# A change to a kernel

A Trainium2 kernel in Tile for eight cores. Each change is traced through the code before it is run; then its result is given, and at the end why.

## The inputs

From the reference program:

~~~python
kernel_name = 'mk_vit_tower_cls_d1_tok_img768_r4_23d01a'
~~~

The reference program's inputs, by name, type and shape, before any split over the cores:

~~~text
x: bfloat16 [64, 3, 112, 112]
cls_tok: bfloat16 [1, 1, 192]
L0_tok_W: bfloat16 [3840, 192]
L0_tok_b: bfloat16 [192]
L0_tok_gamma: bfloat16 [192]
L0_tok_beta: bfloat16 [192]
L0_attn_Wq: bfloat16 [192, 96]
L0_attn_Wk: bfloat16 [192, 96]
L0_attn_Wv: bfloat16 [192, 192]
L0_attn_Wgk1: bfloat16 [192, 16]
L0_attn_Wgk2: bfloat16 [16, 96]
L0_attn_bgk2: bfloat16 [96]
L0_attn_Wg: bfloat16 [192, 192]
L0_attn_o_norm_w: bfloat16 [16]
L0_attn_Wo: bfloat16 [192, 192]
L0_ffn_f_know: bfloat16 [128, 192, 128]
L0_ffn_r_know: bfloat16 [128, 128, 192]
L0_ffn_W_fk: bfloat16 [192, 64]
L0_ffn_b_fk: bfloat16 [64]
L0_ffn_W_rk: bfloat16 [192, 64]
L0_ffn_b_rk: bfloat16 [64]
L0_ffn_emb_fk: bfloat16 [128, 64]
L0_ffn_emb_rk: bfloat16 [128, 64]
~~~

## The kernel

This version passes the check below.

~~~python
import numpy as np
import concourse.bass as bass
import concourse.tile as tile
from concourse import mybir
F32 = mybir.dt.float32
F16 = mybir.dt.float16
B16 = mybir.dt.bfloat16
I32 = mybir.dt.int32
U16 = mybir.dt.uint16
U32 = mybir.dt.uint32
ALU = mybir.AluOpType
ACT = mybir.ActivationFunctionType
AX = mybir.AxisListType
EPS = 1e-5
CAP = 32
NB = 48
NH = 24
MAIN = 128 * CAP
SLOTS = MAIN + NB * 32
NQ = SLOTS // 64
GAP = 64
OVER = MAIN + GAP
TABLE = SLOTS + GAP
WS = 0.45
TW = 112
def input_shard_spec():
    return {"x": (("core_a", "core_b", "hbm"), None, None, None)}
def bc(ap, shape, *axes):
    for a in axes:
        ap = ap.unsqueeze(a)
    return ap.to_broadcast(list(shape))
class K:
    pass
def constants(tc, nc, k, pool):
    p = np.arange(128)
    t_in = p % 64
    valid = t_in < 50
    cm = ((t_in[:, None] <= np.arange(50)[None, :]) & valid[:, None]).astype(np.float32)
    m4 = (p[:, None] % 32 // 8 == np.arange(4)[None, :]).astype(np.float32)
    m4 = np.repeat(m4[:, :, None], 50, axis=2).reshape(128, 200)
    rst = np.ones((128, 400), np.float32)
    rst[:, ::50] = 0.0
    tri = (p[:, None] < p[None, :]).astype(np.float32)
    trs = tri * valid[:, None]
    vld = np.repeat(valid[:, None], 128, axis=1)
    tid = np.where(valid[:, None], 100 * np.arange(4)[None, :] + 50 * (p[:, None] // 64) + t_in[:, None] + 1, 0)
    tid = np.repeat(tid, 4, axis=1)
    crow = np.tile(CAP * np.arange(128) - 8192, 4)[None, :].repeat(128, axis=0)
    selw = np.zeros((128, 4, 128))
    for h in range(4):
        for m in range(128):
            selw[16 * h + m % 16, h, m] = 1.0
    bi = np.broadcast_to(np.arange(NB, dtype=np.float32), (128, NB))
    selg = np.zeros((128, 7, 128))
    for g in range(7):
        for m in range(128):
            c = m % 16
            q = 16 * g + c if g < 3 else 16 * g + 16 + c if g < 6 else (48, 49, 112, 113)[c % 4]
            selg[q, g, m] = 1.0
    lmask = ((t_in >= 1) & (t_in < 50)).astype(np.float32)
    c = np.arange(TW)
    hc, tc_ = np.where(c < 96, c // 48, (c - 96) // 2), np.where(c < 96, c % 48, 48 + c % 2)
    tokf = np.where(c < 100, 50 * hc + tc_ + 1, -1000)[None, :] + 100 * np.arange(4)[:, None]
    tokf = np.tile(tokf.reshape(1, -1), (128, 1))
    tokr = np.tile(np.arange(1, 401), (128, 1))
    cols = np.stack([lmask, MAIN - CAP - CAP * p, p.astype(np.float32), np.ones(128), np.full(128, EPS), np.full(128, 16 * EPS)], 1)
    def pack(name, parts, np_dt, dt, eng):
        arr = np.ascontiguousarray(np.concatenate([a for _, a in parts], 1).astype(np_dt))
        src = nc.inline_tensor(arr, name=name)
        t = pool.tile([128, arr.shape[1]], dt, name="c_" + name)
        eng.dma_start(out=t[:], in_=src[:, :])
        o = 0
        for nm, a in parts:
            setattr(k, nm, t[:, o:o + a.shape[1]])
            o += a.shape[1]
    parts16 = [("if16", np.eye(128)), ("cm", cm), ("m4", m4), ("rst", rst), ("tid", tid), ("tri", tri),
               ("trs", trs + 8192 * np.eye(128)), ("vld", vld), ("ones", np.ones((128, 128))), ("crow", crow), ("iq", np.tile(np.arange(NQ), (128, 1))),
               ("selw", selw.reshape(128, -1)), ("selg", selg.reshape(128, -1)), ("tokf", tokf), ("tokr", tokr)]
    k.load_cf16 = lambda: pack("cf16", parts16, np.float16, F16, nc.scalar)
    pack("cf32", [("if32", np.eye(128)), ("cols", cols), ("bi", bi), ("thr", np.tile(CAP * np.arange(128) + CAP - 0.5, (128, 1)))], np.float32, F32, nc.gpsimd)
    k.eps = {EPS: k.cols[:, 4:5], 16 * EPS: k.cols[:, 5:6]}
    k.lmask, k.dcol, k.pid, k.one = (k.cols[:, i:i + 1] for i in range(4))
SHIFT = [(0, 0), (-1, -1), (-1, 1), (1, -1), (1, 1)]
def load_front(tc, nc, k, ins, front, early):
    x, W = ins["x"], ins["L0_tok_W"]
    k.XT = front.tile([108, 56, 106], B16, name="XT")
    k.wg = [front.tile([108, 9, 192], B16, name=f"wg{g}") for g in range(5)]
    v = k.XT[:].rearrange("p (b i) q -> p b i q", i=7)
    nc.vector.memset(v[:, :, :, 0:1], 0.0)
    nc.vector.memset(v[:, :, :, 104:106], 0.0)
    nc.vector.memset(v[:, :, 0, :], 0.0)
    nc.vector.memset(v[:, :, 6, :], 0.0)
    load_first(tc, nc, k, ins, early)
    for g in range(5):
        (nc.vector if g < 3 else nc.gpsimd).memset(k.wg[g][:], 0.0)
    Wv = W[:, :].rearrange("(g c py px) e -> g py c (px e)", g=5, c=3, py=16)
    xv = x[:, :, :, :].rearrange("b c (i py) q -> py c b i q", py=16)
    engs = [nc.sync, nc.scalar]
    def load_x(images, queues):
        for b in images:
            for half in range(2):
                q0, j0, p0 = (0, 1, 0) if half == 0 else (8, 0, 54)
                queues[half].dma_start(out=v[p0 + 3:p0 + 51, b, :, j0:j0 + 104], in_=xv[:, :, b, :, q0:q0 + 104])
    load_x((0, 1, 2, 3), engs)
    for g in (0, 3, 1, 4, 2):
        dy, dx = SHIFT[g]
        lo = -dx - -1
        for half in range(2):
            a, b = (lo, 9) if half == 0 else (9, lo + 16)
            p0 = 54 * half + 3 * (1 - dy)
            m0 = a - 9 * half
            engs[half].dma_start(out=k.wg[g][p0:p0 + 48, m0:m0 + b - a, :].rearrange("p m e -> p (m e)"),
                                 in_=Wv[g][:, :, (a - lo) * 192:(b - lo) * 192])
    load_x((4, 5), engs)
    load_x((6, 7), (nc.gpsimd, nc.gpsimd))
    k.load_cf16()
    for b in (0, 4):
        for half in range(2):
            p0 = 54 * half
            bs = slice(b, b + 4)
            r3 = lambda ap: ap.rearrange("p b i q -> p b (i q)")
            e0, e1 = (nc.gpsimd, nc.gpsimd) if b == 0 else (nc.sync, nc.sync)
            e0.dma_start(out=r3(v[p0:p0 + 3, bs, 1:7, :]), in_=r3(v[p0 + 48:p0 + 51, bs, 0:6, :]))
            e1.dma_start(out=r3(v[p0 + 51:p0 + 54, bs, 0:6, :]), in_=r3(v[p0 + 3:p0 + 6, bs, 1:7, :]))
    load_weights(tc, nc, k, ins, early)
    load_router(tc, nc, k, ins, early)
def load_first(tc, nc, k, ins, pool):
    k.tokb = pool.tile([96, 2], F32, name="tokb")
    nc.gpsimd.dma_start(out=k.tokb[:], in_=ins["L0_tok_b"][:].rearrange("(h p) -> p h", p=96))
def load_router(tc, nc, k, ins, pool):
    def w(name, shape, dt=B16):
        return pool.tile(list(shape), dt, name=name)
    k.Wrb = w("Wrb", [96, 2, 128])
    k.embb = w("embb", [128, 128])
    k.rb = w("rb", [128, 1], F32)
    for i, nm in enumerate(("fk", "rk")):
        nc.gpsimd.dma_start(out=k.embb[:, 64 * i:64 * i + 64], in_=ins["L0_ffn_emb_" + nm][:, :])
        nc.gpsimd.dma_start(out=k.Wrb[:, :, 64 * i:64 * i + 64], in_=ins["L0_ffn_W_" + nm][:, :].rearrange("(p j) s -> p j s", j=2))
        nc.gpsimd.dma_start(out=k.rb[64 * i:64 * i + 64], in_=ins["L0_ffn_b_" + nm][:].unsqueeze(1))
def load_weights(tc, nc, k, ins, pool):
    def w(name, shape, dt=B16):
        return pool.tile(list(shape), dt, name=name)
    k.gam = w("gam", [128, 192])
    k.bet = w("bet", [128, 192])
    nc.vector.memset(k.bet[:], 0.0)
    nc.sync.dma_start(out=k.gam[:], in_=ins["L0_tok_gamma"][:].unsqueeze(0).to_broadcast([128, 192]))
    for half in range(2):
        nc.scalar.dma_start(out=k.bet[64 * half + 1:64 * half + 50], in_=ins["L0_tok_beta"][:].unsqueeze(0).to_broadcast([49, 192]))
        nc.scalar.dma_start(out=k.bet[64 * half:64 * half + 1], in_=ins["cls_tok"][:, 0, :])
    k.nbg = w("nbg", [96, 1], F32)
    nc.gpsimd.dma_start(out=k.nbg[:], in_=ins["L0_attn_bgk2"][:].unsqueeze(1))
    k.onw = w("onw", [96, 1], F32)
    nc.gpsimd.dma_start(out=k.onw[:], in_=ins["L0_attn_o_norm_w"][:].unsqueeze(0).to_broadcast([6, 16]))
    def mat(eng, nm, key, n):
        t = w(nm, [96, 2, n])
        eng.dma_start(out=t[:], in_=ins[key][:, :].rearrange("(h p) n -> p h n", p=96))
        return t
    k.Wg1 = mat(nc.sync, "Wg1", "L0_attn_Wgk1", 16)
    k.Wg2 = w("Wg2", [16, 96])
    nc.scalar.dma_start(out=k.Wg2[:], in_=ins["L0_attn_Wgk2"][:, :])
    k.Wq, k.Wk = mat(nc.sync, "Wq", "L0_attn_Wq", 96), mat(nc.scalar, "Wk", "L0_attn_Wk", 96)
    k.Wvg = w("Wvg", [96, 2, 384])
    for i, key in enumerate(("L0_attn_Wv", "L0_attn_Wg")):
        (nc.sync, nc.scalar)[i].dma_start(out=k.Wvg[:, :, 192 * i:192 * i + 192], in_=ins[key][:, :].rearrange("(h p) n -> p h n", p=96))
    k.Wob = mat(nc.sync, "Wo", "L0_attn_Wo", 192)
    k.Wo = w("Wo2", [96, 2, 192], F16)
def load_experts(tc, nc, k, ins, pool):
    k.Fall = pool.tile([128, 128 * 256], B16, name="F")
    k.F = k.Fall[0:96].rearrange("p (n c) -> p n c", n=128)
    fv = ins["L0_ffn_f_know"][:, :, :].rearrange("n (p j) r -> p n (j r)", j=2)
    k.R = pool.tile([128, 128 * 192 + 64], B16, name="R")
    rv = ins["L0_ffn_r_know"][:, :, :].rearrange("n r d -> r n d")
    for q in range(4):
        nc.sync.dma_start(out=k.F[:, 32 * q:32 * q + 32, :], in_=fv[:, 32 * q:32 * q + 32, :])
    nc.gpsimd.memset(k.R[:, 128 * 192:], 0.0)
    for q in range(4):
        nc.sync.dma_start(out=k.R[:, 32 * q * 192:(32 * q + 32) * 192].rearrange("p (n d) -> p n d", d=192),
                          in_=rv[:, 32 * q:32 * q + 32, :])
class Psum:
    def __init__(self, mm, ls):
        self.rings = {"mm": mm, "ls": ls}
    def mm(self):
        return self.rings["mm"].tile([128, 512], F32, name="mm")
    def ls(self):
        return self.rings["ls"].tile([128, 512], F32, name="ls")
def pair_stats(nc, k, sm, srcs, tag):
    mv = sm.tile([128, 2, 2], F32, name="mv" + tag)
    for i in range(2):
        st = sm.tile([128, 6], F32, name=f"st{tag}{i}")
        nc.vector.bn_stats(st[:], srcs[i])
        nc.vector.bn_aggr(mv[:, i], st[:])
    return mv, rstd(nc, k, sm, mv[:, :, 1], EPS, tag)
def rstd(nc, k, sm, var, eps, tag):
    r = sm.tile([128, var.shape[-1]], F32, name="r" + tag)
    nc.scalar.activation(r[:], var, ACT.Ln, bias=k.eps[eps])
    nc.scalar.activation(r[:], r[:], ACT.Exp, scale=-0.5)
    return r
def embed_weights(tc, nc, k, work):
    s1 = work.tile([108, 9 * 192], F16, name="s1")
    s2 = work.tile([108, 9 * 192], F16, name="s2")
    k.we = work.tile([108, 9, 192], F16, name="we")
    f = lambda t: t[:].rearrange("p m e -> p (m e)")
    nc.vector.tensor_tensor(s1[:], f(k.wg[0]), f(k.wg[3]), op=ALU.add)
    nc.vector.tensor_tensor(s2[:], f(k.wg[1]), f(k.wg[4]), op=ALU.add)
    nc.vector.tensor_tensor(s1[:], s1[:], s2[:], op=ALU.add)
    nc.vector.tensor_tensor(f(k.we), s1[:], f(k.wg[2]), op=ALU.add)
    k.tokT = work.tile([96, 2, 512], F32, name="tokT")
    nc.gpsimd.memset(k.tokT[:].rearrange("p h (b t) -> p (h b) t", t=64)[:, :, 0:1], 0.0)
    nc.gpsimd.memset(k.tokT[:].rearrange("p h (b t) -> p (h b) t", t=64)[:, :, 50:64], 0.0)
def embed(tc, nc, k, work, P, A):
    tv = k.tokT[:].rearrange("p h (b t) -> p h b t", t=64)
    for h in range(2):
        pc = P.mm()[0:96, 0:196]
        for m in range(9):
            nc.tensor.matmul(pc, k.we[:, m, 96 * h:96 * h + 96], k.XT[:, 28 * A:28 * A + 28, m:m + 97:16], start=(m == 0), stop=(m == 8))
        nc.scalar.activation(tv[:, h, 4 * A:4 * A + 4, 1:50], pc.rearrange("p (b t) -> p b t", t=49), ACT.Identity, bias=k.tokb[:, h:h + 1])
    pt = P.ls()[:, 0:384].rearrange("p (i d) -> p i d", i=2)
    for i in range(2):
        j = 2 * A + i
        for h in range(2):
            nc.tensor.transpose(pt[:, i, 96 * h:96 * h + 96], k.tokT[:, h, 128 * j:128 * j + 128], k.if32[0:96, 0:96])
    mv, r = pair_stats(nc, k, work, [pt[:, 0], pt[:, 1]], f"a{A}")
    nc.vector.tensor_scalar(r[:], r[:], k.lmask, None, op0=ALU.mult)
    xh = work.tile([128, 2, 192], F32, name=f"xh{A}")
    for i in range(2):
        nc.vector.scalar_tensor_tensor(xh[:, i], pt[:, i], mv[:, i, 0:1], k.gam[:], op0=ALU.subtract, op1=ALU.mult)
        nc.vector.scalar_tensor_tensor(k.h[:, 2 * A + i, :], xh[:, i], r[:, i:i + 1], k.bet[:], op0=ALU.mult, op1=ALU.add)
def attention_gates(tc, nc, k, work, P, H):
    T = f"_{H}"
    mv, r = pair_stats(nc, k, work, [k.h[:, 2 * H], k.h[:, 2 * H + 1]], f"b{H}")
    xn = work.tile([128, 2, 192], F16, name="xn" + T)
    pt = f16v(P.ls(), 512)[0:96].rearrange("p (h t) -> p h t", h=2)
    for i in range(2):
        nc.vector.tensor_scalar(xn[:, i], k.h[:, 2 * H + i], mv[:, i, 0:1], r[:, i:i + 1], op0=ALU.subtract, op1=ALU.mult)
        for h in range(2):
            nc.tensor.transpose(pt[:, h, 128 * i:128 * i + 128], xn[:, i, 96 * h:96 * h + 96], k.if16)
    x = k.xnT[H] = work.tile([96, 2, 256], F16, name="xnT" + T)
    nc.scalar.copy(x[:], pt)
    def feat(dst, W):
        for h in range(2):
            nc.tensor.matmul(dst, W[:, h, :], x[:, h, :], start=(h == 0), stop=(h == 1))
    cv = lambda ap: ap.rearrange("p (b t) -> p b t", t=64)[:, :, 0:50]
    c3 = lambda ap: ap.rearrange("p (b t) -> p b t", t=50)
    pz = P.ls()
    feat(pz[0:16, 0:256], k.Wg1)
    u = work.tile([16, 256], F16, name="u" + T)
    nc.scalar.copy(u[:], pz[0:16, 0:256])
    nc.tensor.matmul(pz[0:96, 256:512], k.Wg2[:], u[:], start=True, stop=True)
    pq = P.ls()
    feat(pq[0:96, 0:256], k.Wq)
    feat(pq[0:96, 256:512], k.Wk)
    a = work.tile([96, 200], F32, name="ga" + T)
    nc.scalar.activation(c3(a[:]), cv(pz[0:96, 256:512]), ACT.Exp, bias=k.nbg[:], scale=-1.0)
    nc.scalar.activation(a[:], a[:], ACT.Ln, bias=k.one[0:96])
    G = work.tile([96, 200], F32, name="G" + T)
    nc.vector.tensor_tensor_scan(G[:], k.rst[0:96, 0:200], a[:], 0.0, op0=ALU.mult, op1=ALU.add)
    nc.vector.tensor_tensor(c3(a[:]), c3(G[:]), c3(G[:])[:, :, 24:25].to_broadcast([96, 4, 50]), op=ALU.subtract)
    ep = work.tile([96, 200], F32, name="ep" + T)
    nc.scalar.activation(ep[:], a[:], ACT.Exp, scale=-1.0 / 16)
    en = work.tile([96, 200], F32, name="en" + T)
    nc.scalar.activation(en[:], a[:], ACT.Exp, scale=1.0 / 16)
    qt = work.tile([96, 200], F16, name="qt" + T)
    nc.vector.tensor_tensor(c3(qt[:]), cv(pq[0:96, 0:256]), c3(ep[:]), op=ALU.mult)
    k.qm[H] = work.tile([96, 4, 4, 50], F16, name="qm" + T)
    nc.vector.tensor_tensor(k.qm[H][:], bc(c3(qt[:]), [96, 4, 4, 50], 2), bc(k.m4[0:96].rearrange("p (a t) -> p a t", t=50), [96, 4, 4, 50], 1),
                            op=ALU.mult)
    k.kt[H] = work.tile([96, 216], F16, name="kt" + T)
    nc.gpsimd.memset(k.kt[H][:, 200:216], 0.0)
    nc.vector.tensor_tensor(c3(k.kt[H][:, 0:200]), cv(pq[0:96, 256:512]), c3(en[:]), op=ALU.mult)
def attention_values(tc, nc, k, work, P, H):
    T = f"_{H}"
    k.v[H] = work.tile([128, 2, 192], F16, name="v" + T)
    k.sg[H] = work.tile([128, 2, 192], F32, name="sg" + T)
    e = work.tile([128, 2, 192], F32, name="sge" + T)
    ps = []
    for i in range(2):
        p = P.mm()
        for h in range(2):
            nc.tensor.matmul(p[:, 0:384], k.xnT[H][:, h, 128 * i:128 * i + 128], k.Wvg[:, h, :], start=(h == 0), stop=(h == 1))
        nc.scalar.activation(e[:, i], p[:, 192:384], ACT.Exp, scale=-1.0)
        nc.vector.tensor_copy(k.v[H][:, i], p[:, 0:192])
        ps.append(p)
    nc.scalar.activation(e[:], e[:], ACT.Ln, bias=k.one)
    nc.scalar.activation(e[:], e[:], ACT.Exp, scale=-1.0)
    for i in range(2):
        nc.vector.tensor_tensor(k.sg[H][:, i], ps[i][:, 192:384], e[:, i], op=ALU.mult)
def attention(tc, nc, k, work, P, H):
    T = f"_{H}"
    AT = work.tile([128, 1216], F16, name="AT" + T)
    nc.gpsimd.memset(AT[:, 1200:1216], 0.0)
    for g in range(3):
        pA = P.mm()[:, 0:400].rearrange("p (b c) -> p b c", b=2)
        for img in range(4):
            i = img % 2
            nc.tensor.matmul(pA[64 * i:64 * i + 64, img // 2], k.kt[H][32 * g:32 * g + 32, 50 * img:50 * img + 64],
                             k.qm[H][32 * g:32 * g + 32, img].rearrange("p a t -> p (a t)"), start=True, stop=True)
        nc.vector.scalar_tensor_tensor(AT[:, 400 * g:400 * g + 400].rearrange("p (a t) -> p a t", t=50),
                                       pA.rearrange("p b (a t) -> p (b a) t", t=50), 8 ** -0.5,
                                       bc(k.cm, [128, 8, 50], 1), op0=ALU.mult, op1=ALU.mult)
    o = P.mm()[:, 0:384]
    for hd in range(12):
        for img in range(4):
            i, jj = img % 2, img // 2
            c = 400 * (hd // 4) + 200 * jj + 50 * (hd % 4)
            nc.tensor.matmul(o[64 * i:64 * i + 64, 192 * jj + 16 * hd:192 * jj + 16 * hd + 16], AT[64 * i:64 * i + 50, c:c + 64],
                             k.v[H][64 * i:64 * i + 50, jj, 16 * hd:16 * hd + 16], start=True, stop=True)
    a3 = lambda ap: ap.rearrange("p (a b) -> p a b", b=16)
    fl = lambda t: t[:].rearrange("p i d -> p (i d)")
    sq = work.tile([128, 384], F32, name="sq" + T)
    nc.scalar.activation(sq[:], o, ACT.Square)
    ms = work.tile([128, 24], F32, name="ms" + T)
    nc.vector.tensor_reduce(ms[:], a3(sq[:]), axis=AX.X, op=ALU.add)
    t1 = work.tile([128, 384], F32, name="t1" + T)
    nc.vector.tensor_tensor(t1[:], o, fl(k.sg[H]), op=ALU.mult)
    r = rstd(nc, k, work, ms[:], 16 * EPS, "o" + T)
    y = work.tile([128, 384], F16, name="y" + T)
    nc.vector.tensor_tensor(a3(y[:]), a3(t1[:]), bc(r[:], [128, 24, 16], 2), op=ALU.mult)
    pt = f16v(P.ls(), 512)[0:96].rearrange("p (h t) -> p h t", h=2)
    for i in range(2):
        for h in range(2):
            nc.tensor.transpose(pt[:, h, 128 * i:128 * i + 128], y[:, 192 * i + 96 * h:192 * i + 96 * h + 96], k.if16)
    yT = work.tile([96, 2, 256], F16, name="yT" + T)
    nc.scalar.copy(yT[:], pt)
    pw = P.ls()[:, 0:384]
    for i in range(2):
        for h in range(2):
            nc.tensor.matmul(pw[:, 192 * i:192 * i + 192], yT[:, h, 128 * i:128 * i + 128], k.Wo[:, h, :], start=(h == 0), stop=(h == 1))
    hv = k.h[:, 2 * H:2 * H + 2].rearrange("p i d -> p (i d)")
    nc.vector.tensor_tensor(hv, pw, hv, op=ALU.add)
def router_weights(tc, nc, k, work, P):
    WrT = work.tile([128, 2, 97], F32, name="WrT")
    sq = work.tile([128, 128], F32, name="esq")
    nc.gpsimd.tensor_tensor(sq[:], k.embb[:], k.embb[:], op=ALU.mult)
    ss = work.tile([128, 2], F32, name="ess")
    nc.vector.tensor_reduce(ss[:], sq[:].rearrange("p (a b) -> p a b", a=2), axis=AX.X, op=ALU.add)
    nc.vector.tensor_scalar(ss[:], ss[:], 1e-36, None, op0=ALU.max)
    nc.scalar.activation(ss[:], ss[:], ACT.Ln)
    nc.scalar.activation(ss[:], ss[:], ACT.Exp, scale=0.5)
    nc.vector.tensor_scalar(ss[:], ss[:], 1e-8, None, op0=ALU.add)
    nc.vector.reciprocal(ss[:], ss[:])
    en = work.tile([128, 128], F32, name="embn")
    nc.vector.tensor_tensor(en[:].rearrange("p (a b) -> p a b", a=2), k.embb[:].rearrange("p (a b) -> p a b", a=2),
                            bc(ss[:], [128, 2, 64], 2), op=ALU.mult)
    EB = work.tile([128, 256], F32, name="EB")
    nc.gpsimd.memset(EB[:], 0.0)
    Wr = work.tile([96, 2, 128], F32, name="Wr")
    nc.gpsimd.tensor_copy(Wr[:], k.Wrb[:])
    pt = P.ls()[:, 0:128]
    nc.tensor.transpose(pt, en[:], k.if32)
    nc.vector.tensor_copy(EB[0:64, 0:128], pt[0:64, :])
    nc.vector.tensor_copy(EB[64:128, 128:256], pt[64:128, :])
    for j in range(2):
        pw = P.ls()[:, 0:96]
        nc.tensor.transpose(pw, Wr[:, j, :], k.if32[0:96, 0:96])
        nc.scalar.copy(WrT[:, j, 0:96], pw)
        if j == 0:
            nc.gpsimd.tensor_copy(WrT[:, j, 96:97], k.rb[:])
        n = 97 - j
        pl = P.ls()[:, 0:256]
        nc.tensor.matmul(pl[0:n], WrT[:, j, 0:n], EB[:], start=True, stop=True)
        nc.scalar.copy(k.WE[0:n, 0, j], pl[0:n])
        nc.vector.tensor_tensor(k.WE[0:n, 1, j], pl[0:n], k.WE[0:n, 0, j], op=ALU.subtract)
def route_setup(tc, nc, k, keep, work, P):
    k.xg = keep.tile([128, 400, 2], F16, name="xg")
    nc.gpsimd.memset(k.xg[96:128], 0.0)
    k.zr = k.xg[96:97].rearrange("p t j -> p (t j)")[:, 0:512]
    k.xs16 = work.tile([97, 2, 2, 512], F16, name="xsp")
    nc.gpsimd.memset(k.xs16[96:97, 0, 0, :], 1.0)
    k.M = keep.tile([128, 2, 4, 128], F16, name="M")
    k.E = keep.tile([128, 2, 4, 128], F16, name="E")
    k.iota = keep.tile([128, NQ, 16], F16, name="iota")
    nc.gpsimd.tensor_copy(k.iota[:], bc(k.iq, [128, NQ, 16], 2))
    k.v8 = keep.tile([128, 2, 4, 8], F32, name="v8")
    k.nm = keep.tile([128, 2, 4], F32, name="nm")
    k.Z = keep.tile([128, 2, 4], F32, name="Z")
    k.L = [rank_banks(nc, keep, P, k, 0)]
def route(tc, nc, k, work, P, H):
    T = f"_{H}"
    mv, r = pair_stats(nc, k, work, [k.h[:, 2 * H], k.h[:, 2 * H + 1]], f"c{H}")
    xn = work.tile([128, 2, 192], F32, name="xm" + T)
    xs = k.xs16
    for i in range(2):
        j = 2 * H + i
        c = slice(128 * j, 128 * j + 128)
        nc.vector.tensor_scalar(xn[:, i], k.h[:, j], mv[:, i, 0:1], r[:, i:i + 1], op0=ALU.subtract, op1=ALU.mult)
        pt = P.ls()[0:96, 0:256].rearrange("p (h t) -> p h t", h=2)
        for h in range(2):
            nc.tensor.transpose(pt[:, h, :], xn[:, i, h:192:2], k.if32)
        nc.scalar.copy(xs[0:96, 0, :, c], pt)
        nc.vector.tensor_tensor(xs[0:96, 1, :, c], pt, xs[0:96, 0, :, c], op=ALU.subtract)
        l = P.mm()[:, 0:256]
        n = 0
        for a, b in ((0, 0), (0, 1), (1, 0)):
            for h in range(2):
                kr = 97 if h == 0 and a == 0 else 96
                nc.tensor.matmul(l, xs[0:kr, a, h, c], k.WE[0:kr, b, h], start=(n == 0), stop=(n == 5))
                n += 1
        k.lg.append(l)
        masks(nc, k, 0, j)
        if j > 0:
            rank_tile(nc, k, k.L[0], j - 1)
        nc.gpsimd.tensor_copy(k.xg[0:96, 100 * j:100 * j + 100, :].rearrange("p (i t) j -> p j i t", t=50),
                              xs[0:96, 0, :, c].rearrange("p j (i t) -> p j i t", t=64)[:, :, :, 0:50])
def masks(nc, k, r, j):
    l, v8, nm = k.lg[j][:, 128 * r:128 * r + 128], k.v8[:, r, j], k.nm[:, r, j:j + 1]
    nc.vector.max(v8, l)
    nc.vector.tensor_scalar(nm, v8[:, 0:1], -1.0, float(np.log(WS)), op0=ALU.mult, op1=ALU.add)
    nc.scalar.activation(k.E[:, r, j, :], l, ACT.Exp, bias=nm, accum_out=k.Z[:, r, j:j + 1])
    nc.vector.tensor_scalar(k.M[:, r, j, :], l, v8[:, 3:4], None, op0=ALU.is_ge)
def f16v(t, n):
    return t[:, 0:n // 2].bitcast(F16)
def rank_banks(nc, keep, ps, k, r):
    L = K()
    L.T, L.r = f"_{r}", r
    L.sp, L.pc = ps.ls(), ps.ls()
    nc.tensor.matmul(L.sp[:], k.ones[0:1], k.crow[0:1], start=True, stop=False)
    return L
def tiles(t):
    return t[:].rearrange("p (j n) -> p j n", j=4)
def rank_tile(nc, k, L, j):
    m, sp, last = k.M[:, L.r, j], tiles(L.sp), j == 3
    nc.tensor.matmul(L.pc[:, 0:1], m, k.vld[:, 0:1], start=(j == 0), stop=last)
    nc.tensor.matmul(sp[:, j], k.trs, m, start=False, stop=False)
    nc.tensor.matmul(sp[:, j], k.if16, k.E[:, L.r, j], start=False, stop=last)
    if not last:
        nc.tensor.matmul(sp[:, j + 1:4], k.vld, bc(m, [128, 3 - j, 128], 1), start=False, stop=False)
def ranks(tc, nc, k, work, L):
    T, pc = L.T, L.pc
    nbi = work.tile([128, 1], I32, name="nbi" + T)
    nc.vector.tensor_scalar(nbi[:], pc[:, 0:1], 1.0 / 32, (31 - CAP) / 32 - 31 / 64, op0=ALU.mult, op1=ALU.add)
    nbh = work.tile([128, 1], F16, name="nbh" + T)
    nc.vector.tensor_scalar(nbh[:], nbi[:], 0.0, None, op0=ALU.max)
    L.nbh = nbh
    nc.tensor.matmul(pc[:, 1:2], k.tri, nbh[:], start=True, stop=True)
    yield
    D = work.tile([128, 1], F32, name="D" + T)
    nc.vector.tensor_scalar(D[:], pc[:, 1:2], 32.0, k.dcol, op0=ALU.mult, op1=ALU.add)
    dg = work.tile([128, 128], F16, name="dg" + T, tag="dg")
    nc.vector.tensor_scalar(dg[:], k.if16, D[:], None, op0=ALU.mult)
    nc.tensor.matmul(pc[:, 128:256], k.ones, dg[:], start=True, stop=True)
    yield
    Dr = work.tile([128, 128], F16, name="Dr" + T, tag="Dr")
    nc.scalar.copy(Dr[:], pc[:, 128:256])
    o = work.tile([128, 512], F16, name="o" + T, tag="o")
    nc.vector.tensor_tensor(tiles(o), tiles(L.sp), bc(k.thr, [128, 4, 128], 1), op=ALU.is_gt)
    nc.vector.tensor_tensor(tiles(o), tiles(o), bc(Dr[:], [128, 4, 128], 1), op=ALU.mult)
    g = work.tile([128, 512], F32, name="g" + T, tag="oT")
    nc.vector.tensor_tensor(g[:], L.sp[:], o[:], op=ALU.add)
    L.pk = work.tile([128, 4, 8], F32, name="pk" + T)
    for j in range(4):
        nc.vector.max(L.pk[:, j], tiles(g)[:, j])
    yield
def overflow_experts(tc, nc, k, keep, work, ps, L):
    T, pc = L.T, L.pc
    obe = work.tile([128, 1], F32, name="obe" + T)
    nc.vector.tensor_tensor(obe[:], pc[:, 1:2], L.nbh[:], op=ALU.add)
    cmp = work.tile([128, NB], F16, name="cmp" + T)
    nc.vector.tensor_scalar(cmp[:], k.bi, obe[:], None, op0=ALU.is_ge)
    nc.tensor.matmul(pc[0:1, 256:256 + NB], k.ones[:, 0:1], cmp[:], start=True, stop=True)
    nc.tensor.matmul(pc[0:1, 256 + NB:257 + NB], k.ones[:, 0:1], L.nbh[:], start=True, stop=True)
    L.eb = keep.tile([1, NB + 4], I32, name="eb" + T)
    nc.vector.tensor_scalar(L.eb[0:1, 0:NB + 1], pc[0:1, 256:257 + NB], 127.0, None, op0=ALU.min)
def extract(tc, nc, k, keep, work, ps, r, L):
    T = L.T
    pk = L.pk[:, :, 0:4]
    s3 = [128, 4, 4]
    bi = work.tile(s3, I32, name="bi" + T)
    nc.vector.tensor_scalar(bi[:], pk, 1.0 / 64, -63.0 / 128, op0=ALU.mult, op1=ALU.add)
    L.ab = ab = work.tile([128, 2, 4, 4], F16, name="ab" + T)
    nc.vector.tensor_copy(ab[:, 1], bi[:])
    aw = work.tile(s3, F32, name="aw" + T)
    nc.vector.scalar_tensor_tensor(aw[:], bi[:], -64.0, pk, op0=ALU.mult, op1=ALU.add)
    ai = work.tile(s3, I32, name="ai" + T)
    nc.vector.tensor_copy(ai[:], aw[:])
    nc.vector.tensor_copy(ab[:, 0], ai[:])
    L.aw, L.ai = aw, ai
def lists_slots(tc, nc, k, keep, work, ps, L):
    T, ab = L.T, L.ab
    f = lambda ap: ap.rearrange("p j k -> p (j k)")
    oA = work.tile([128, 64, 16], F16, name="oA" + T, tag="oA")
    oB = work.tile([128, NQ, 16], F16, name="oB" + T, tag="oB")
    oT = work.tile([128, 64, 16], F16, name="oT" + T, tag="oT")
    pt = ps.ls()
    for h in range(2):
        e = slice(8 * h, 8 * h + 8)
        nc.vector.tensor_tensor(oB[:, :, e], k.iota[:, :, e], bc(f(ab[:, 1])[:, e], [128, NQ, 8], 1), op=ALU.is_equal)
        nc.vector.tensor_tensor(oA[:, :, e], k.iota[:, 0:64, e], bc(f(ab[:, 0])[:, e], [128, 64, 8], 1), op=ALU.is_equal)
        nc.vector.tensor_tensor(oT[:, :, e], oA[:, :, e], bc(k.tid[:, e], [128, 64, 8], 1), op=ALU.mult)
        for n in range(8 * h, 8 * h + 8):
            nc.tensor.matmul(pt[0:64, 0:NQ], oT[:, :, n], oB[:, :, n], start=(n == 0), stop=(n == 15))
    yield
    L.oA, L.oB = oA, oB
    L.tl = tl = work.tile([64, NQ], F16, name="tl" + T)
    nc.vector.tensor_copy(tl[:], pt[0:64, 0:NQ])
    L.ix = keep.tile([128, 4 * NQ + 8], U16, name="ix" + T)
    nc.gpsimd.memset(L.ix[:, 4 * NQ:], 0)
    L.ixo = L.ix[:, MAIN // 16:]
    pt = ps.ls()
    for h in range(4):
        nc.tensor.matmul(pt[:, NQ * h:NQ * h + NQ], k.selw[0:64, 128 * h:128 * h + 128], tl[:], start=True, stop=True)
    nc.vector.tensor_scalar(L.ix[:, 0:4 * NQ].rearrange("p (c h) -> p h c", h=4), pt[:, 0:4 * NQ].rearrange("p (h c) -> p h c", h=4), -1.0, 0.0,
                            op0=ALU.add, op1=ALU.max)
    yield
def lists_choices(tc, nc, k, work, r, L):
    T = L.T
    kj = lambda ap: ap.rearrange("p j k -> p k j")
    np_ = 2 if r == 0 else 1
    sab = work.tile([128, 2, 4, 4], F16, name="sab" + T)
    nc.vector.tensor_scalar(sab[:, 1], kj(L.ab[:, 1]), MAIN / 64, 64.0 / np_, op0=ALU.min, op1=ALU.mult)
    e = work.tile([128, 4, 4], F32, name="e" + T)
    nc.vector.tensor_tensor(e[:], kj(L.aw[:]), kj(L.ab[:, 0]), op=ALU.subtract)
    S = work.tile([128, 4], F32, name="S" + T)
    nc.vector.tensor_reduce(S[:], e[:].rearrange("p k j -> p j k"), axis=AX.X, op=ALU.add)
    nc.vector.scalar_tensor_tensor(S[:], k.Z[:, r, :], 1e-8, S[:], op0=ALU.mult, op1=ALU.add)
    nc.vector.reciprocal(S[:], S[:])
    wh = work.tile([128, np_, 4, 4], F32, name="wh" + T)
    if r == 0:
        od = work.tile([128, 4, 4], I32, name="od" + T)
        nc.vector.tensor_scalar(od[:], L.ai[:], 1, None, op0=ALU.bitwise_and)
        odf = work.tile([128, 4, 4], F32, name="odf" + T)
        nc.vector.tensor_copy(odf[:], kj(od[:]))
        a = work.tile([128, 4, 4], F32, name="a" + T)
        nc.vector.tensor_tensor(a[:], kj(L.ab[:, 0]), odf[:], op=ALU.subtract)
        nc.vector.tensor_scalar(sab[:, 0], a[:], 0.5, None, op0=ALU.mult)
        nc.vector.tensor_tensor(e[:], e[:], bc(S[:], [128, 4, 4], 1), op=ALU.mult)
        w = e
        nc.vector.tensor_tensor(wh[:, 1], e[:], odf[:], op=ALU.mult)
        nc.vector.tensor_tensor(wh[:, 0], e[:], wh[:, 1], op=ALU.subtract)
    else:
        nc.vector.tensor_copy(sab[:, 0], kj(L.ab[:, 0]))
        nc.vector.tensor_tensor(wh[:, 0], e[:], bc(S[:], [128, 4, 4], 1), op=ALU.mult)
        w = wh[:, 0]
    L.sab = sab
    L.w16 = work.tile([128, 4, 4], F16, name="w16" + T)
    nc.vector.tensor_tensor(L.w16[:], w[:].rearrange("p k j -> p j k"), k.vld[:, 0:16].rearrange("p (j k) -> p j k", k=4), op=ALU.mult)
    L.wh = work.tile([128, 4, 32], F16, name="whr" + T)
    nc.vector.tensor_copy(L.wh[:, :, 0:16 * np_], bc(wh[:].rearrange("p a k j -> p (a k j)"), [128, 4, 16 * np_], 1))
    if r == 1:
        nc.gpsimd.memset(L.wh[:, :, 16:32], 0.0)
def lists_back(tc, nc, k, keep, work, bank, L):
    T, sab = L.T, L.sab
    L.ixc = keep.tile([128, 120], U16, name="ixc" + T)
    nc.gpsimd.memset(L.ixc[:, 112:120], 0)
    pt = bank()
    for g in range(7):
        for a in range(2):
            nc.tensor.matmul(pt[:, 16 * g:16 * g + 16], k.selg[:, 128 * g:128 * g + 128], sab[:, a].rearrange("p k j -> p (k j)"), start=(a == 0), stop=(a == 1))
    nc.vector.tensor_copy(L.ixc[:, 0:112].rearrange("p (c g) -> p g c", g=7), pt[:, 0:112].rearrange("p (g c) -> p g c", c=16))
def lists_over(tc, nc, k, work, bank, L, Wt, tok):
    T = L.T
    ob = work.tile([128, 24, 16], F16, name="obw" + T, tag="obw")
    nc.vector.tensor_tensor(ob[:], L.oB[:, MAIN // 64:, :], bc(L.w16[:].rearrange("p j k -> p (j k)"), [128, 24, 16], 1), op=ALU.mult)
    pt = bank()
    for n in range(16):
        nc.tensor.matmul(pt[0:64, 0:24], L.oA[:, :, n], ob[:, :, n], start=(n == 0), stop=(n == 15))
    yield
    tw = work.tile([64, 24], F16, name="tw" + T)
    nc.vector.tensor_copy(tw[:], pt[0:64, 0:24])
    pt = bank()
    for h in range(2):
        for i, t in enumerate((L.tl[:, MAIN // 64:], tw[:])):
            nc.tensor.matmul(pt[64 * h:64 * h + 64, 12 * i:12 * i + 12], k.if16[0:64, 0:64], t[:, h:24:2], start=True, stop=True)
    sw = work.tile([128, 24], F32, name="sw" + T)
    nc.vector.tensor_copy(sw[:], pt[:, 0:24])
    yield
    for h in range(2):
        for g in range(6 * h, 6 * h + 6):
            nc.vector.tensor_scalar(Wt[:, g], tok, sw[:, g:g + 1], sw[:, 12 + g:13 + g], op0=ALU.is_equal, op1=ALU.mult)
        yield
def lists_weights(tc, nc, k, work, bank, r, L, wB):
    T = L.T
    np_ = 2 if r == 0 else 1
    pw = f16v(bank(), 128)
    nc.tensor.transpose(pw, L.wh[:].rearrange("p g c -> p (g c)"), k.if16)
    wT = work.tile([128, TW], F16, name="wT" + T)
    nc.gpsimd.memset(wT[:], 0.0)
    pwv = pw.rearrange("p (h t) -> p h t", h=2)
    nc.vector.tensor_copy(wT[:, 0:96].rearrange("p (h t) -> p h t", h=2), pwv[:, :, 0:48])
    nc.vector.tensor_copy(wT[:, 96:100].rearrange("p (h t) -> p h t", h=2), pwv[:, :, 48:50])
    L.wB = wB
    todo = [(kk, a) for kk in range(4) for a in range(np_)]
    for i in range(0, 4 * np_, 4):
        pb = [bank() for g in range(4)]
        for j in range(4):
            for g in range(4):
                kk, a = todo[i + g]
                c = 32 * g + 16 * a + 4 * kk + j
                nc.tensor.matmul(pb[g][:, TW * j:TW * j + TW], k.if16[32 * g:32 * g + 32, c:c + 1].to_broadcast([32, 128]), wT[32 * g:32 * g + 32],
                                 start=True, stop=True)
        for g in range(4):
            kk, a = todo[i + g]
            if np_ == 2:
                nc.scalar.copy(L.wB[:, kk, :, a], pb[g][:, 0:4 * TW])
            else:
                nc.scalar.copy(L.wB[:, kk], bc(pb[g][:, 0:4 * TW], [128, 4 * TW, 2], 2))
        yield
def gather_lists(nc, dst, src, idx, total):
    o = 0
    while o < total:
        n = min(960, total - o)
        n += -n % 6
        nc.gpsimd.indirect_copy(dst[:, o:o + n], src, idx[:, o // 16:(o + n + 15) // 16], i_know_this_is_slow=True)
        o += n
def gather_over(nc, dst, src, L, h):
    n = 32 * NH
    nc.gpsimd.indirect_copy(dst[:, n * h:n * h + n], src, L.ixo[:, n // 16 * h:n // 16 * h + n // 16], i_know_this_is_slow=True)
def gather_back(nc, dst, src, idx):
    for h in range(2):
        nc.gpsimd.indirect_copy(dst[:, 900 * h:900 * h + 900], src, idx[:, 56 * h:56 * h + 57], i_know_this_is_slow=True)
def load_ids(nc, L, b):
    return nc.values_load_multi_w_load_instructions(L.eb[0:1, b:b + 4], engines=(mybir.EngineType.SP,), min_val=0, max_val=127,
                                                    skip_runtime_bounds_check_because="clamped to 127 when written")[1]
def overflow_count(nc, L, *engines):
    return nc.values_load(L.eb[0:1, NB:NB + 1], engines=tuple(getattr(mybir.EngineType, e) for e in engines), min_val=0, max_val=NB)
def load_over(nc, tc, L, dst, src):
    nblk = overflow_count(nc, L, "SP")
    for b in range(0, NH, 4):
        with tc.If(nblk > b):
            for i, e in enumerate(load_ids(nc, L, b)):
                nc.sync.dma_start(out=dst[:, b + i:b + i + 1, :], in_=src[:, bass.ds(e, 1), :])
def load_late(nc, L, dst, src):
    for b in range(NH, NB, 4):
        for i, e in enumerate(load_ids(nc, L, b)):
            nc.sync.dma_start(out=dst[:, b - NH + i:b - NH + i + 1, :], in_=src[:, bass.ds(e, 1), :])
def experts_f(tc, nc, k, L, big, ps):
    xs = big.tile([128, MAIN + 8], F32, name="xs", tag="A")
    xo = big.tile([128, NB * 32], F32, name="xo", tag="A2")
    k.hs = big.tile([128, OVER], B16, name="hs", tag="B")
    ht = k.Fall[:, 13056:13056 + 1536]
    k.hso = k.Fall[:, 6144:7680].rearrange("p (g r) -> p g r", g=12)
    nc.vector.memset(k.hs[:, MAIN:OVER], 0.0)
    src = k.xg[:].rearrange("p t j -> p (t j)").bitcast(F32)
    xs16 = xs[0:96, 0:MAIN].bitcast(F16).rearrange("p (s j) -> p s j", j=2)
    xo16 = xo[0:96, :].bitcast(F16).rearrange("p (s j) -> p s j", j=2)
    k.gather_main = lambda: gather_lists(nc, xs, src, L.ix, MAIN)
    k.gather_over = lambda h: gather_over(nc, xo, src, L, h)
    def block(q):
        pt = ps.mm()
        for n in range(16):
            e = 16 * q + n
            for j in range(2):
                nc.tensor.matmul(pt[:, 32 * n:32 * n + 32], k.F[:, e, 128 * j:128 * j + 128], xs16[:, 32 * e:32 * e + 32, j], start=(j == 0), stop=(j == 1))
        nc.scalar.copy(k.hs[:, 512 * q:512 * q + 512], pt[:])
    def over(q):
        pt = ps.mm()
        for n in range(12):
            b = 12 * q + n
            for j in range(2):
                nc.tensor.matmul(pt[:, 32 * n:32 * n + 32], k.FO[b // NH][:, b % NH, 128 * j:128 * j + 128], xo16[:, 32 * b:32 * b + 32, j],
                                 start=(j == 0), stop=(j == 1))
        nc.scalar.copy(ht[:, 384 * q:384 * q + 384], pt[:, 0:384])
    def turn(q):
        pt = ps.mm()
        for g in range(3):
            c = 384 * q + 128 * g
            nc.tensor.matmul(pt[:, 128 * g:128 * g + 128], ht[:, c:c + 128], k.if16, start=True, stop=True)
        nc.scalar.copy(k.hso[:, 3 * q:3 * q + 3, :].rearrange("p g r -> p (g r)"), pt[:, 0:384])
    return block, over, turn
def combine_f(tc, nc, k, L, big, ps):
    hgw = big.tile([128, MAIN + 8], F32, name="hgw", tag="A")
    hsp = k.hs[:].bitcast(F32)
    pts = []
    def gather():
        gather_back(nc, hgw[:, 0:1800], hsp, L.ixc)
    def over(Wt, h):
        if h == 0:
            pts.append(ps.mm())
        for g in range(6 * h, 6 * h + 6):
            nc.tensor.matmul(pts[0][:, 0:4 * TW], k.hso[:, g, :], Wt[:, g, :], start=(g == 0), stop=False)
    def part():
        h16 = hgw[:, 0:1800].bitcast(B16)
        pt = pts[0]
        for kk in range(4):
            c = 1800 * (kk // 2) + 8 * TW * (kk % 2)
            hw = h16[:, c:c + 8 * TW]
            nc.vector.tensor_tensor(hw, hw, L.wB[:, kk].rearrange("p t a -> p (t a)"), op=ALU.mult)
            for a in range(2):
                nc.tensor.matmul(pt[:, 0:4 * TW], k.if16, hw.rearrange("p (t a) -> p t a", a=2)[:, :, a], start=False, stop=(kk == 3 and a == 1))
        k.hT = big.tile([128, 400], B16, name="hT")
        v = pt[:, 0:4 * TW].rearrange("p (j c) -> p j c", c=TW)
        ov = k.hT[:].rearrange("p (j h t) -> p j h t", h=2, t=50)
        nc.scalar.copy(ov[:, :, :, 0:48], v[:, :, 0:96].rearrange("p j (h t) -> p j h t", h=2))
        nc.vector.tensor_copy(ov[:, :, :, 48:50], v[:, :, 96:100].rearrange("p j (h t) -> p j h t", h=2))
    return gather, over, part
def experts_r(tc, nc, k, L, big, ps, weights, over_w, Wt, rv):
    os = k.Fall[:, 0:2 * OVER].bitcast(F16).rearrange("p (s j) -> p s j", j=2)
    nc.vector.tensor_scalar(os[:, MAIN:OVER].rearrange("p s j -> p (s j)"), k.hT[:, 0:2 * GAP], 3e38, None, op0=ALU.is_gt)
    og = k.Fall[:, 12928:16528].bitcast(F32)
    k.every = big.tile([100, 8, 768], B16, name="every", tag="A")
    xs, xo = k.Fall[:, 22096:26200], k.Fall[:, 26200:27736]
    oo = big.tile([128, 12, 192], F16, name="oo", tag="A2")
    gather_lists(nc, xs, k.hT[:], L.ix, MAIN)
    gather_over(nc, xo, k.hT[:], L, 0)
    for q in range(8):
        pt = [ps.mm() for j in range(2)]
        for n in range(16):
            b = 16 * q + n
            for j in range(2):
                nc.tensor.matmul(pt[j][:, 32 * n:32 * n + 32], k.R[:, 192 * b + j:192 * b + j + 255:2], xs[:, 32 * b:32 * b + 32], start=True, stop=True)
        nc.scalar.copy(os[:, 512 * q:512 * q + 512, 0], pt[0][:])
        nc.vector.tensor_copy(os[:, 512 * q:512 * q + 512, 1], pt[1][:])
    gather_back(nc, og, k.Fall[:, 0:2 * OVER].bitcast(F32), L.ixc)
    next(weights)
    def blocks(h):
        for q in range(3 * h, 3 * h + 3):
            pt = ps.mm()
            for n in range(8):
                b = 8 * q + n
                nc.tensor.matmul(pt[32 * (n % 4):32 * (n % 4) + 32, 192 * (n // 4):192 * (n // 4) + 192], xo[:, 32 * b:32 * b + 32], k.RO[h][:, b % NH, :],
                                 start=True, stop=True)
            nc.scalar.copy(oo[:, 2 * q:2 * q + 2, :].rearrange("p g d -> p (g d)"), pt[:, 0:384])
    def comb(h):
        for g in range(6 * h, 6 * h + 6):
            for G in range(2):
                for par in range(2):
                    nc.tensor.matmul(pts[G][0:100, 192 * par:192 * par + 192], Wt[:, g, 200 * G + par:200 * G + 200:2], oo[:, g, :],
                                     start=(g == par == 0), stop=False)
    for _ in range(2):
        next(over_w)
    blocks(0)
    pts = [ps.ls() for t in range(2)]
    comb(0)
    with tc.If(overflow_count(nc, L, "SP", "PE", "Activation", "DVE", "Pool") > NH):
        load_late(nc, L, k.RO[1], rv)
        gather_over(nc, xo, k.hT[:], L, 1)
        blocks(1)
        next(over_w)
        comb(1)
    o16 = og[0:96].bitcast(F16)
    ow = k.Fall[0:96, 22096:22096 + 3200].bitcast(F16).rearrange("p (k j h t a) -> p k j h t a", k=4, j=4, h=2, t=50)
    for kk in range(4):
        c = 1800 * (kk // 2) + 8 * TW * (kk % 2)
        src = o16[:, c:c + 8 * TW].rearrange("p (j c) -> p j c", j=4)
        wb = L.wB[0:96, kk].rearrange("p (j t) a -> p j (t a)", j=4)
        for (t0, t1, c0) in ((0, 48, 0), (48, 50, 96)):
            n = t1 - t0
            vw = lambda ap: ap[:, :, 2 * c0:2 * c0 + 4 * n].rearrange("p j (h t) -> p j h t", h=2)
            nc.vector.tensor_tensor(ow[:, kk, :, :, t0:t1].rearrange("p j h t a -> p j h (t a)"), vw(src), vw(wb), op=ALU.mult)
        tok = ow[:, kk].rearrange("p j h t a -> p (j h t) a")
        for G in range(2):
            for c in range(4):
                par, a = c // 2, c % 2
                nc.tensor.matmul(pts[G][0:100, 192 * par + a:192 * par + 192:2], tok[:, 200 * G + par:200 * G + 200:2, a], k.if16[0:96, 0:96],
                                 start=False, stop=(kk == c == 3))
    k.ob = k.Fall[0:100, 21328:22096].rearrange("p (g d) -> p g d", g=2)
    for G in range(2):
        nc.vector.tensor_tensor(k.ob[:, G, :], pts[G][0:100, 0:384], k.hp[:, G, :], op=ALU.add)
def send(tc, nc, k, outs, big):
    every = k.every[:]
    with tc.collective(replica_groups=[list(range(8))], shared_outs=[every], sems=1) as cc:
        (recv,) = cc.sems
        inc = cc.remote_dma_broadcast_einops(every, k.ob.rearrange("p g d -> p (g d)"), remote_sem=recv, repeat="R p f -> S p R f")
        cc.wait_inc(recv, 16, acquire=[every])
    out = outs[0][:, :, :].rearrange("b t d -> (b t d)").rearrange("(c m f) -> m c f", m=100, f=384)
    ev = every.rearrange("p r (g f) -> p (r g) f", f=384)
    for i in range(4):
        for eng, h in ((nc.sync, 0), (nc.scalar, 1)):
            p = slice(50 * h, 50 * h + 50)
            eng.dma_start(out=out[p, 4 * i:4 * i + 4], in_=ev[p, 4 * i:4 * i + 4])
def ffn(tc, nc, k, ins, keep, big, work, P):
    L, L1 = k.L[0], rank_banks(nc, keep, P, k, 1)
    over_x = big.tile([128, NB // 2 * 256], B16, name="FO")
    nc.gpsimd.memset(over_x[:].bitcast(F32), 0.0)
    blk = lambda t: t.rearrange("p (n c) -> p n c", n=NB // 2)
    k.FO = blk(over_x[0:96]), blk(k.Fall[0:96, 0:6144])
    k.RO = blk(over_x[:, 0:4608]), blk(k.Fall[:, 8320:12928])
    fv = ins["L0_ffn_f_know"][:, :, :].rearrange("n (p j) r -> p n (j r)", j=2)
    rv = ins["L0_ffn_r_know"][:, :, :].rearrange("n r d -> r n d")
    rank_tile(nc, k, L, 3)
    for _ in ranks(tc, nc, k, work, L):
        pass
    overflow_experts(tc, nc, k, keep, work, P, L)
    load_over(nc, tc, L, k.FO[0], fv)
    k.hp = big.tile([100, 2, 384], F32, name="hp")
    for b in range(8):
        for par in range(2):
            p0 = 64 * (b % 2) + par
            nc.sync.dma_start(out=k.hp[25 * (b % 4):25 * (b % 4) + 25, b // 4, 192 * par:192 * par + 192], in_=k.h[p0:p0 + 50 - par:2, b // 2, :])
    for j in range(4):
        masks(nc, k, 1, j)
        rank_tile(nc, k, L1, j)
    extract(tc, nc, k, keep, work, P, 0, L)
    slots = lists_slots(tc, nc, k, keep, work, P, L)
    next(slots)
    next(slots)
    block, over, turn = experts_f(tc, nc, k, L, big, P)
    k.gather_main()
    k.gather_over(0)
    lists_choices(tc, nc, k, work, 0, L)
    lists_back(tc, nc, k, keep, work, P.mm, L)
    weights = lists_weights(tc, nc, k, work, P.mm, 0, L, big.tile([128, 4, 4 * TW, 2], F16, name="wB"))
    rank1 = ranks(tc, nc, k, work, L1)
    Wt = k.Fall[:, 7680:7680 + 48 * TW].bitcast(F16).rearrange("p (g t) -> p g t", g=12)
    over_w = lists_over(tc, nc, k, work, P.ls, L, Wt, k.tokf)
    next(rank1)
    for q in range(8):
        block(q)
        if q == 0:
            next(rank1)
            next(rank1)
        if q == 4:
            overflow_experts(tc, nc, k, keep, work, P, L1)
    gather, comb, part = combine_f(tc, nc, k, L, big, P)
    gather()
    next(weights)
    next(over_w)
    over(0)
    next(over_w)
    over(1)
    next(over_w)
    next(weights)
    for q in range(2):
        turn(q)
    extract(tc, nc, k, keep, work, P, 1, L1)
    slots = lists_slots(tc, nc, k, keep, work, P, L1)
    next(slots)
    next(slots)
    comb(Wt, 0)
    with tc.If(overflow_count(nc, L, "SP", "PE", "Activation", "DVE", "Pool") > NH):
        load_late(nc, L, k.FO[1], fv)
        k.gather_over(1)
        next(over_w)
        for q in (2, 3):
            over(q)
        for q in (2, 3):
            turn(q)
        comb(Wt, 1)
    load_over(nc, tc, L1, k.RO[0], rv)
    part()
    lists_choices(tc, nc, k, work, 1, L1)
    lists_back(tc, nc, k, keep, work, P.ls, L1)
    Wr = k.Fall[:, 16528:21328].bitcast(F16).rearrange("p (g t) -> p g t", t=400)
    over_w = lists_over(tc, nc, k, work, P.ls, L1, Wr, k.tokr)
    next(over_w)
    wB = k.Fall[:, 29080:29080 + 32 * TW].bitcast(F16).rearrange("p (k t a) -> p k t a", k=4, a=2)
    experts_r(tc, nc, k, L1, big, P, lists_weights(tc, nc, k, work, P.ls, 1, L1, wB), over_w, Wr, rv)
def kernel(tc, ins, outs):
    nc = tc.nc
    k = K()
    k.xnT, k.qm, k.kt, k.v, k.sg, k.lg = {}, {}, {}, {}, {}, []
    nc.scalar.preload_act_table_set("natural_log_exp_and_others")
    with tc.sbuf_pool(name="keep", bufs=1) as keep, tc.psum_pool(name="pm", bufs=4) as mm, tc.psum_pool(name="pls", bufs=4) as ls:
        P = Psum(mm, ls)
        k.h = keep.tile([128, 4, 192], F32, name="h")
        k.WE = keep.tile([97, 2, 2, 256], F16, name="WE")
        with tc.sbuf_pool(name="early", bufs=1) as early:
            with tc.sbuf_pool(name="front", bufs=1) as front:
                with tc.manual_schedule(engines={mybir.EngineType.SP, mybir.EngineType.Pool, mybir.EngineType.Activation, mybir.EngineType.DVE}):
                    constants(tc, nc, k, keep)
                    load_front(tc, nc, k, ins, front, early)
                    load_experts(tc, nc, k, ins, keep)
                with tc.sbuf_pool(name="w1", bufs=1) as work:
                    embed_weights(tc, nc, k, work)
                    for A in range(2):
                        embed(tc, nc, k, work, P, A)
            with tc.sbuf_pool(name="w2", bufs=1) as work:
                nc.gpsimd.tensor_scalar(k.nbg[:], k.nbg[:], -1.0, None, op0=ALU.mult)
                nc.gpsimd.tensor_scalar(k.Wo[:], k.Wob[:], k.onw[:], 4.0, op0=ALU.mult, op1=ALU.mult)
                route_setup(tc, nc, k, keep, work, P)
                attention_gates(tc, nc, k, work, P, 0)
                attention_values(tc, nc, k, work, P, 0)
                attention_gates(tc, nc, k, work, P, 1)
                attention(tc, nc, k, work, P, 0)
                attention_values(tc, nc, k, work, P, 1)
                router_weights(tc, nc, k, work, P)
                attention(tc, nc, k, work, P, 1)
                route(tc, nc, k, work, P, 0)
                route(tc, nc, k, work, P, 1)
        with tc.sbuf_pool(name="big", bufs=1) as big, tc.sbuf_pool(name="w4", bufs=1) as work:
            with tc.manual_schedule(engines={mybir.EngineType.PE}):
                ffn(tc, nc, k, ins, big, big, work, P)
            send(tc, nc, k, outs, big)
~~~

## The check

Each version is built for the chip and then run in the instruction-level simulator with its race detector on. The run must end, and the outputs must be finite and agree with the reference within bounds. A version can fail by a data race, a semaphore race, a deadlock, NaN or inf, wrong values, a read of memory that it has not written, or a refusal by the build. The simulator fills memory that was never written with NaN and refuses most reads of bytes that still belong to an earlier tile. Tile gives a tile its slot at its first write; tiles of one tag take their slots in the order in which the code first writes them, while other ready work may be reordered; a deadlock over slots is found when the kernel is built.

## Change 1, to the kernel above

~~~diff
--- before.py
+++ after.py
@@ -1,6 +1,7 @@
 import numpy as np
 import concourse.bass as bass
 import concourse.tile as tile
+from concourse.libnrt import PhysicalAddress, get_dma_mask_from_physical, logical_to_physical_core_id
 from concourse import mybir
 F32 = mybir.dt.float32
 F16 = mybir.dt.float16
@@ -747,10 +748,17 @@
         nc.vector.tensor_tensor(k.ob[:, G, :], pts[G][0:100, 0:384], k.hp[:, G, :], op=ALU.add)
 def send(tc, nc, k, outs, big):
     every = k.every[:]
+    ob = k.ob.rearrange("p g d -> p (g d)")
     with tc.collective(replica_groups=[list(range(8))], shared_outs=[every], sems=1) as cc:
         (recv,) = cc.sems
-        inc = cc.remote_dma_broadcast_einops(every, k.ob.rearrange("p g d -> p (g d)"), remote_sem=recv, repeat="R p f -> S p R f")
-        cc.wait_inc(recv, 16, acquire=[every])
+        for arm in tc.SwitchCoreId([mybir.EngineType.Pool]):
+            rank = arm.logical % 8
+            phys = [logical_to_physical_core_id(arm.logical - rank + r, arm.node_id_4) for r in range(8)]
+            masks = [get_dma_mask_from_physical(p, phys[0]) for p in phys]
+            dst = PhysicalAddress.from_phys(phys[0], node_id=arm.node_id_4)
+            cc.remote_dma(every[:, rank, :], ob, remote_sem=recv, pid=dst.pnc, routing_id=dst.rid, dma_engine_mask=masks[rank])
+            if rank == 0:
+                cc.wait_inc(recv, sum(m.bit_count() for m in masks), acquire=[every])
     out = outs[0][:, :, :].rearrange("b t d -> (b t d)").rearrange("(c m f) -> m c f", m=100, f=384)
     ev = every.rearrange("p r (g f) -> p (r g) f", f=384)
     for i in range(4):
~~~

### Trace

1. Hunks. (a) A new import: `PhysicalAddress`, `get_dma_mask_from_physical`, `logical_to_physical_core_id`. (b) In `send`, `ob` names the `[100, 768]` view of `k.ob`. The broadcast and the common `cc.wait_inc(recv, 16, ...)` go. In their place stands a Pool `SwitchCoreId` with one arm per core; each arm issues one `cc.remote_dma` into `every[:, rank, :]`, and only the `rank == 0` arm waits on `recv`. Touched: `every` (big, tag "A", B16 `[100, 8, 768]`), `k.ob`, semaphore `recv`. The eight output DMAs after it are unaltered.

2. Shapes. `k.ob` is `k.Fall[0:100, 21328:22096]`, 768 bf16 columns on 100 partitions. `every[:, rank, :]` is 100 partitions by 768 columns at offset 768·rank. Rank 0 lands at 0..767, rank 3 at 2304..3071, rank 7 at 5376..6143. Sizes and dtypes agree, and the eight slices are disjoint. SBUF to SBUF through a DMA is legal.

3. Which core receives? For a core with `arm.logical` = 0, `rank` = 0 and the physical list starts at logical 0. For logical 3, `arm.logical - rank + r` gives 0..7 again. For logical 7 the same list results. So `phys[0]` is one core for all arms, and `dst` is built from `phys[0]` in every arm. The loop has no second destination. Eight writes are issued in all, every one into rank 0's SBUF, where the removed call had `repeat="R p f -> S p R f"`, filling an R slot on each destination core S.

4. Is the wait value on rank 0 reachable? The count is `sum(m.bit_count() for m in masks)`, one increment for each DMA engine of the eight masks, and sender `rank` uses `masks[rank]`. The Trainium skill's DMA page describes each participating engine's last descriptor as a strongly ordered +1 on the semaphore. If a remote DMA with an explicit mask counts that way, the sum is met exactly and only after all eight payloads land. The former 16 belonged to the broadcast's own engine split, so the difference is not itself an error. How `remote_dma` sets its increment is not printed.

5. Can a sender overwrite rank 0's slot "A" while `hgw` is still read there? `every` shares tag "A" with `xs` and `hgw`. `shared_outs=[every]` stays on the collective, and peers wait for its ready signals. `hgw` is last used in `part()`, before `experts_r`. The printed lines leave this to the collective, as earlier, with no new early access found.

6. Source side: `k.ob` is written by the two DVE adds closing `experts_r`, with `k.Fall` tracked by Tile. Every arm reads it through `ob`, the same bytes as earlier. The name is defined before the arms. This place holds.

7. What do ranks 1 to 7 read afterwards? The code below the collective is common to all cores: `ev = every.rearrange(...)`, then for i = 0 on sync and scalar, `out[p, 0:4] <- ev[p, 0:4]`; a middle trip i = 2 reads chunks 8..11, i.e. ranks 4 and 5; the last, i = 3, reads chunks 12..15, ranks 6 and 7. Nothing guards these DMAs by rank. On core 3, who writes `every`? Its own arm writes the destination core's copy at slice 3, not its own. No other arm targets core 3. No local copy of `k.ob` into `every` exists; the only mentions of `k.every` are the `big.tile` in `experts_r` and `send`. So none of core 3's 6144 columns receives a byte.

8. What lies there then? The slot is 16416 bytes a partition: `xs` of `experts_f`, then `hgw`, gathered in 0:1800 as fp32, 7200 bytes. `every` covers 12288 bytes. Bytes 0..7199 belong to `hgw` and the rest to `xs` or to nothing valid. The output DMAs on seven cores thus read data of earlier tiles. The simulator refuses such a read; unrefused, it would store unrelated activations or NaN in seven of eight outputs.

9. Could something make those cores wait? Their arms contain no `wait_inc`, and `acquire=[every]` stands only under `if rank == 0`. If the builder requires the acquisition in every arm it might refuse earlier; that check is not visible. No wait on ranks 1 to 7 lacks its increment, so no hang shows.

10. Weighing: rank 0's gather looks consistent. On ranks 1 to 7 the output DMAs read an `every` that nothing writes, on every schedule. Wrong output values come second, a builder refusal third; a pass would need those cores' reads and outputs to be ignored. The forecast is a refused read of stale tile data.

Verdict before the run: it reads memory that it has not written, or goes out of bounds (chance of passing: 17 in 100).

### Result

The version read memory that it had not written, or went out of bounds.

~~~text
concourse.bass_interp.WorkerFailure: Worker process crashed during simulation: 3 (exit code 1), 5 (exit code 1), 8 (exit code 1)
Worker 3 raised RuntimeError: Attempt to read data for sbuf tensor every_1918 (id: 189) accessed memory that's potentially conflicting with
- hgw_1382 (line 661, id: 166)
(The other workers' errors are in this exception's `raised`, and on stderr.)
~~~

## Trying a fix

Steps 7 and 8 found this: on worker 3 `every_1918` is read where `hgw_1382` still owns the bytes, because every `dst` is `phys[0]`. A repair can send each slice to all eight cores and announce each receiver's own count, since every core writes the whole output.

~~~diff
--- before.py
+++ after.py
@@ -755,9 +755,10 @@
             rank = arm.logical % 8
             phys = [logical_to_physical_core_id(arm.logical - rank + r, arm.node_id_4) for r in range(8)]
-            masks = [get_dma_mask_from_physical(p, phys[0]) for p in phys]
-            dst = PhysicalAddress.from_phys(phys[0], node_id=arm.node_id_4)
-            cc.remote_dma(every[:, rank, :], ob, remote_sem=recv, pid=dst.pnc, routing_id=dst.rid, dma_engine_mask=masks[rank])
-            if rank == 0:
-                cc.wait_inc(recv, sum(m.bit_count() for m in masks), acquire=[every])
+            masks = [get_dma_mask_from_physical(p, phys[rank]) for p in phys]
+            for r in range(8):
+                dst = PhysicalAddress.from_phys(phys[r], node_id=arm.node_id_4)
+                cc.remote_dma(every[:, rank, :], ob, remote_sem=recv, pid=dst.pnc, routing_id=dst.rid,
+                              dma_engine_mask=get_dma_mask_from_physical(phys[rank], phys[r]))
+            cc.wait_inc(recv, sum(m.bit_count() for m in masks), acquire=[every])
     out = outs[0][:, :, :].rearrange("b t d -> (b t d)").rearrange("(c m f) -> m c f", m=100, f=384)
     ev = every.rearrange("p r (g f) -> p (r g) f", f=384)
~~~

Each core now receives eight disjoint slices, and its output DMAs wait for all of them. Sender and receiver evaluate the same mask for each pair, so the announced total matches if `remote_dma` adds one per mask bit. That increment was never tested by the first run's message. The count is the main risk; the addressing and the shapes follow the changed code. Chance of passing: 66 in 100.

The patched version passed the check.

The pass confirms that `every` has a writer on all cores and that the announced totals are met; it was not run on a chip. That `remote_dma` adds one per mask bit remains a guess at left-out lines, though the pass agrees with it.

The patch cures the fault. It gives up the single destination: each core now issues eight sends instead of one. The output DMAs in `send` could be guarded by core instead, which would keep the gather, so sending to all eight cores is not the only repair. Whether outputs left unwritten on seven cores would be accepted is not printed.

## Why change 1 failed

The deciding rule is the check's: most reads of bytes that still belong to an earlier tile are refused, and each core that reads a receive buffer needs data in its own copy. Before the change the broadcast filled all eight slices on every core, and `acquire=[every]` held the output DMAs for its count. A wait alone would not help: `cc.wait_inc` merely announces a count, and the join's padding to rank 0's total supplies no data.

On a chip seven cores would store stale activations to `outs[0]` (not run). Whether those stores spoil the result depends on how the eight outputs are combined, which is not printed.

The trace in hindsight. The forecast was right. Steps 3 and 7 decided it, and both hold: one destination for eight sends, then output DMAs that no rank guards.

Step 9 infers from "Their arms contain no `wait_inc`" that nothing makes those cores wait; in fact the join pads them to rank 0's total, which changes nothing about the missing data. Its doubt over a builder refusal is answered by the first run, which reached the simulator with the wait under `rank == 0`.

Step 8 is right that bytes 0..7199 belong to `hgw`: that tile is declared `[128, MAIN + 8]` in F32 and spans all 16416 bytes of the slot, but past byte 7199 the slot merely still holds what was gathered into `xs`. The message names `hgw` alone.

Steps 4 and 5 rested on left-out lines: the increment per masked DMA and the ready signals. The patched version keeps the masked `cc.remote_dma`, a summed wait and `shared_outs=[every]`, and the check accepts them there. It puts the wait in every arm, so its pass says nothing of a wait under `rank == 0` alone.

To carry over. When a broadcast to all cores is replaced by sends to one core, check every later read of the receive buffer on the cores that no longer receive: it needs a guard by core, a local writer or a send to that core.
